# A change to a kernel

A Trainium2 kernel in Tile for eight cores. Each change is traced through the code before it is run; then its result is given, and at the end why.

## The inputs

From the reference program:

~~~python
kernel_name = 'mk_prb_d1_jaxref_r8_cf0fcd'
_drawn_inputs = setup_float32
def setup_float32(seed: int=0):
    np.random.seed(seed)
    _w = jnp.asarray
    def _L0_attn_setup():
        import jax, jax.numpy as jnp
        import numpy as np
        N_HEAD = 16
        NEG_INF = jnp.finfo(jnp.float32).min
        key = jax.random.key(0)
        k1, k2, k3, k4 = jax.random.split(key, 4)
        B, T, C = (4, 256, 128)
        x = jax.random.normal(k1, (B, T, C), dtype=jnp.float32)
        w_attn = jax.random.normal(k2, (C, 3 * C), dtype=jnp.float32) * C ** (-0.5)
        w_proj = jax.random.normal(k3, (C, C), dtype=jnp.float32) * C ** (-0.5)
        decay_raw = jax.random.normal(k4, (N_HEAD,), dtype=jnp.float32)
        return {'x': x, 'w_attn': w_attn, 'w_proj': w_proj, 'decay_raw': decay_raw}
    _L0_attn_in = _L0_attn_setup()
    def _L0_ffn_setup():
        import jax, jax.numpy as jnp
        import numpy as np
        B, T, D = (2, 256, 128)
        E, DFF, TOPK = (8, 512, 2)
        TEMPERATURE = 1.0
        key = jax.random.key(0)
        k_x, k_w1, k_w2, k_r = jax.random.split(key, 4)
        x = jax.random.normal(k_x, (B, T, D), dtype=jnp.float32)
        W1 = jax.random.normal(k_w1, (E, DFF, D), dtype=jnp.float32) * 0.02
        W2 = jax.random.normal(k_w2, (E, D, DFF), dtype=jnp.float32) * 0.02
        Wr = jax.random.normal(k_r, (E, D), dtype=jnp.float32) * 0.02
        return {'x': x, 'W1': W1, 'W2': W2, 'Wr': Wr}
    _L0_ffn_in = _L0_ffn_setup()
    _d = {'L0_attn_x': _L0_attn_in['x'], 'L0_attn_w_attn': _L0_attn_in['w_attn'], 'L0_attn_w_proj': _L0_attn_in['w_proj'], 'L0_attn_decay_raw': _L0_attn_in['decay_raw'], 'L0_ffn_W1': _L0_ffn_in['W1'], 'L0_ffn_W2': _L0_ffn_in['W2'], 'L0_ffn_Wr': _L0_ffn_in['Wr']}
    _x0 = _d['L0_attn_x']
    _d['L0_attn_x'] = jax.random.normal(jax.random.fold_in(jax.random.key(0), 1), (8, 512, 128), dtype=_x0.dtype)
    del _x0
    return _d
def setup_float32(seed=0):
    import zlib
    import numpy as np
    out = dict(_drawn_inputs(seed))
    spreads = {}
    factors = {}
    for name, (base, spread) in spreads.items():
        noise = np.random.default_rng([zlib.crc32(name.encode()), seed]).standard_normal(out[name].shape)
        drawn = base * np.exp(spread * noise) if base else spread * noise
        out[name] = jnp.asarray(drawn.astype(out[name].dtype))
    for name, factor in factors.items():
        out[name] = (out[name] * factor).astype(out[name].dtype)
    return out
def setup_inputs():
    return {k: jnp.asarray(v).astype(jnp.bfloat16) for k, v in setup_float32(0).items()}
~~~

## The kernel

This version passes the check below.

~~~python
from contextlib import ExitStack
import concourse.bass as bass
import concourse.tile as tile
from concourse import mybir
from concourse.libnrt import PhysicalAddress, get_dma_mask_from_physical, logical_to_physical_core_id
from concourse.masks import make_identity
F32 = mybir.dt.float32
BF16 = mybir.dt.bfloat16
ACT = mybir.ActivationFunctionType
ALU = mybir.AluOpType
AX = mybir.AxisListType
GROUP = [list(range(8))]
POOL, DVE, ACTE, PE = mybir.EngineType.Pool, mybir.EngineType.DVE, mybir.EngineType.Activation, mybir.EngineType.PE
CAP = 112
def input_shard_spec():
    all8 = ("core_a", "core_b", "hbm")
    return {
        "L0_attn_x": (all8, None, None),
        "L0_ffn_W1": (all8, None, None),
        "L0_ffn_W2": (all8, None, None),
        "L0_attn_decay_raw": (all8,),
    }
def kernel(tc, ins, outs):
    nc = tc.nc
    x_d, wa_d, wp_d = ins["L0_attn_x"], ins["L0_attn_w_attn"], ins["L0_attn_w_proj"]
    dec_d, w1_d, w2_d, wr_d = ins["L0_attn_decay_raw"], ins["L0_ffn_W1"], ins["L0_ffn_W2"], ins["L0_ffn_Wr"]
    out_d = outs[0]
    SCALE = float(8 ** -0.5)
    with tc.sbuf_pool(name="const", bufs=1) as cp, \
         tc.sbuf_pool(name="work", bufs=3) as wk, \
         tc.psum_pool(name="big", bufs=2) as pbig, \
         tc.psum_pool(name="acc", bufs=2) as pacc, \
         tc.psum_pool(name="yps", bufs=1) as pyp, \
         tc.tile_pool(name="dram", bufs=1, space=bass.MemoryType.DRAM) as dp, \
         tc.manual_schedule(engines={POOL, DVE, ACTE, PE}):
        nc.scalar.preload_act_table_set("natural_log_exp_and_others")
        x = cp.tile([128, 4, 128], BF16, name="x")
        nc.sync.dma_start(out=x[:], in_=x_d[0].rearrange("(p t) d -> p t d", t=4))
        dec = cp.tile([128, 2], BF16, name="dec")
        nc.scalar.dma_start(out=dec[:], in_=dec_d[:].unsqueeze(0).to_broadcast([128, 2]))
        wa = cp.tile([128, 384], BF16, name="wa")
        nc.sync.dma_start(out=wa[:], in_=wa_d[:, :])
        w1 = cp.tile([128, 4, 128], BF16, name="w1")
        nc.sync.dma_start(out=w1[:], in_=w1_d[0].rearrange("(t p) d -> p t d", p=128))
        w2 = cp.tile([128, 512], BF16, name="w2")
        nc.sync.dma_start(out=w2[:], in_=w2_d[0])
        wr = cp.tile([8, 128], BF16, name="wr")
        nc.sync.dma_start(out=wr[:], in_=wr_d[:, :])
        wp = cp.tile([128, 128], BF16, name="wp")
        nc.sync.dma_start(out=wp[:], in_=wp_d[:, :])
        zero = cp.tile([128, 512], BF16, name="zero")
        nc.gpsimd.memset(zero[:], 0.0)
        ypt = [pyp.tile([128, 512], F32, name=f"yp{i}") for i in range(2)]
        yp = [y[:, 0:288].rearrange("p (a h d) -> p a h d", a=2, h=16) for y in ypt]
        def warm(n):
            for _ in range(n):
                nc.tensor.matmul(ypt[1][:, 288:512], zero[:, 0:128], zero[:, 0:224], start=True, stop=True)
        warm(16)
        dist = cp.tile([128, 512], F32, name="dist")
        nc.gpsimd.iota(dist[:], pattern=[[1, 512]], base=0, channel_multiplier=-1,
                       allow_small_or_imprecise_dtypes=True)
        ident = cp.tile([128, 128], BF16, name="ident")
        make_identity(nc, ident[:])
        hmask = cp.tile([128, 16], F32, name="hmask")
        nc.gpsimd.memset(hmask[:], 1.0)
        nc.gpsimd.affine_select(out=hmask[:], in_=hmask[:], compare_op=ALU.is_ge, fill=0.0, base=0,
                                pattern=[[-8, 16]], channel_multiplier=1)
        nc.gpsimd.affine_select(out=hmask[:], in_=hmask[:], compare_op=ALU.is_ge, fill=0.0, base=7,
                                pattern=[[8, 16]], channel_multiplier=-1)
        ones = cp.tile([128, 128], BF16, name="ones")
        nc.gpsimd.memset(ones[:], 1.0)
        tri = cp.tile([128, 128], BF16, name="tri")
        nc.gpsimd.affine_select(out=tri[:], in_=ones[:], compare_op=ALU.is_ge, fill=0.0, base=0,
                                pattern=[[1, 128]], channel_multiplier=-1)
        va = cp.tile([128, 4, 16, 9], BF16, name="va")
        nc.gpsimd.memset(va[:], 1.0)
        iot = cp.tile([128, 8, CAP], BF16, name="iot")
        nc.gpsimd.iota(iot[:], pattern=[[0, 8], [1, CAP]], base=1, channel_multiplier=0, allow_small_or_imprecise_dtypes=True)
        iop = cp.tile([128, 1], F32, name="iop")
        nc.gpsimd.iota(iop[:], pattern=[[0, 1]], base=1, channel_multiplier=1, allow_small_or_imprecise_dtypes=True)
        nc.vector.tensor_scalar(dist[:], dist[:], 0.0, None, op0=ALU.max)
        lg = cp.tile([128, 512], F32, name="lg")
        nc.scalar.activation(lg[:], dist[:], ACT.Ln, bias=1.0)
        sp = cp.tile([128, 2], F32, name="sp")
        sp2 = cp.tile([128, 2], F32, name="sp2")
        sp3 = cp.tile([128, 2], F32, name="sp3")
        dcy = cp.tile([128, 2], F32, name="dcy")
        tmine = [cp.tile([128, 512], BF16, name=f"tmine{j}") for j in range(2)]
        toep = [cp.tile([128, 8, 512], BF16, name=f"toep{j}") for j in range(2)]
        wmine = cp.tile([128, 1024], BF16, name="wmine")
        wall = cp.tile([128, 8, 1024], BF16, name="wall")
        every = cp.tile([128, 8, 512], BF16, name="every")
        st = cp.tile([128, 4, 6], F32, name="st")
        mv = cp.tile([128, 4, 2], F32, name="mv")
        ve = cp.tile([128, 4], F32, name="ve")
        lnv = cp.tile([128, 4], F32, name="lnv")
        rstd = cp.tile([128, 4], F32, name="rstd")
        xn = cp.tile([128, 4, 128], BF16, name="xn")
        for i in range(2):
            for t in (2 * i, 2 * i + 1):
                nc.vector.bn_stats(st[:, t, :], x[:, t, :])
            for t in (2 * i, 2 * i + 1):
                nc.vector.bn_aggr(mv[:, t, :], st[:, t, :])
            hs = slice(2 * i, 2 * i + 2)
            nc.vector.tensor_scalar(ve[:, hs], mv[:, hs, 1], 1e-5, None, op0=ALU.add)
            nc.scalar.activation(lnv[:, hs], ve[:, hs], ACT.Ln)
            nc.scalar.activation(rstd[:, hs], lnv[:, hs], ACT.Exp, scale=-0.5)
        nc.vector.scalar_tensor_tensor(sp[:], dec[:], -1.0, dec[:], op0=ALU.mult, op1=ALU.min)
        nc.scalar.activation(sp2[:], sp[:], ACT.Exp)
        nc.scalar.activation(sp3[:], sp2[:], ACT.Ln, bias=1.0)
        for t in range(4):
            nc.vector.tensor_scalar(xn[:, t, :], x[:, t, :], mv[:, t, 0:1], rstd[:, t:t + 1],
                                    op0=ALU.subtract, op1=ALU.mult)
        nc.vector.scalar_tensor_tensor(dcy[:], dec[:], 0.0, sp3[:], op0=ALU.max, op1=ALU.add)
        def decay_table(j):
            u = wk.tile([128, 512], F32, name="u")
            nc.scalar.activation(u[:], lg[:], ACT.Ln, bias=1.0, scale=dcy[:, j:j + 1])
            nc.scalar.activation(tmine[j][:], u[:], ACT.Exp, scale=-1.0)
            nc.gpsimd.affine_select(out=tmine[j][:, 0:128], in_=tmine[j][:, 0:128],
                                    compare_op=ALU.is_ge, fill=0.0, base=0,
                                    pattern=[[1, 128]], channel_multiplier=-1)
        comm = ExitStack()
        cc = comm.enter_context(tc.collective(replica_groups=GROUP, shared_outs=[toep[0][:], toep[1][:], wall[:]], sems=3))
        inc = []
        def share(dst, src):
            inc.append(cc.remote_dma_broadcast_einops(dst[:], src[:], remote_sem=cc.sems[len(inc)], repeat="R p f -> S p R f"))
        decay_table(0)
        share(toep[0], tmine[0])
        decay_table(1)
        share(toep[1], tmine[1])
        pt = pacc.tile([128, 1024], BF16, name="acc")
        for f in range(4):
            nc.tensor.transpose(pt[:, f * 128:(f + 1) * 128], w1[:, f, :], ident[:])
        for f in range(4):
            nc.tensor.transpose(pt[:, 512 + f * 128:512 + (f + 1) * 128], w2[:, f * 128:(f + 1) * 128], ident[:])
        wrT = cp.tile([128, 8], BF16, name="wrT")
        pw = pbig.tile([128, 8], BF16, name="big")
        nc.tensor.transpose(pw[:], wr[:], ident[0:8, 0:8])
        nc.scalar.copy(wrT[:], pw[:])
        warm(6)
        pxt = pacc.tile([128, 512], BF16, name="acc")
        for t in range(4):
            nc.tensor.transpose(pxt[:, t * 128:(t + 1) * 128], xn[:, t, :], ident[:])
        xnT = cp.tile([128, 512], BF16, name="xnT")
        nc.vector.tensor_copy(xnT[:].rearrange("d (p t) -> d t p", t=4), pxt[:].rearrange("d (t p) -> d t p", t=4))
        xnT4 = xnT[:].rearrange("d (p t) -> d t p", t=4)
        warm(4)
        psk = pbig.tile([128, 512], F32, name="big")
        psq = pbig.tile([128, 512], F32, name="big")
        nc.tensor.matmul(psk[:], wa[:, 128:256], xnT[:], start=True, stop=True)
        nc.tensor.matmul(psq[:], wa[:, 0:128], xnT[:], start=True, stop=True)
        kT = cp.tile([128, 512], BF16, name="kT")
        nc.vector.tensor_copy(kT[:], psk[:])
        qT = cp.tile([128, 512], BF16, name="qT")
        nc.scalar.copy(qT[:], psq[:])
        lgt = cp.tile([128, 4, 8], F32, name="lgt")
        plg = pacc.tile([128, 4, 8], F32, name="acc")
        for t in range(4):
            nc.tensor.matmul(plg[:, t, :], xnT4[:, t, :], wrT[:], start=True, stop=True)
        nc.scalar.copy(lgt[:], plg[:])
        nc.scalar.copy(wmine[:], pt[:])
        share(wall, wmine)
        nc.gpsimd.memset(every[:], 0.0)
        warm(4)
        heads = [2 * i + j for j in range(2) for i in range(8)]
        km = {}
        def mask_k(n, m=1):
            for h in heads[n:n + m]:
                km[h] = cp.tile([128, 512], BF16, name=f"km{h}")
                nc.vector.tensor_scalar(km[h][:], kT[:], hmask[:, h:h + 1], None, op0=ALU.mult)
        mask_k(0, 2)
        SH = {}
        e_of, p_of = {}, {}
        def score(q, n):
            hs = heads[4 * q:4 * q + 4]
            s = pbig.tile([128, 2, 512], F32, name="big")
            if n < 4:
                for jj in range(2):
                    h = hs[2 * (n // 2) + jj]
                    if n % 2 == 0:
                        nc.tensor.matmul(s[:, jj, :], km[h][:, 0:128], qT[:], start=True, stop=True)
                    else:
                        nc.tensor.matmul(s[:, jj, 0:384], km[h][:, 128:256], qT[:, 128:512], start=True, stop=True)
                        nc.tensor.matmul(s[:, jj, 384:512], km[h][:, 384:512], qT[:, 384:512], start=True, stop=True)
            else:
                for jj in range(4):
                    nc.tensor.matmul(s[:, jj // 2, (jj % 2) * 256:(jj % 2) * 256 + 256], km[hs[jj]][:, 256:384],
                                     qT[:, 256:512], start=True, stop=True)
            e = wk.tile([128, 2, 512], BF16, name="e", bufs=12)
            nc.scalar.activation(e[:], s[:], ACT.Exp, scale=SCALE)
            e_of[q, n] = e
        def weigh(q, n, eng=None):
            eng = eng or (nc.gpsimd if (q, n) in on_pool else nc.vector)
            tp = toep[q // 2]
            e = e_of[q, n]
            p = wk.tile([128, 2, 512], BF16, name="p", bufs=12)
            p_of[q, n] = p
            i0 = 4 * (q % 2) + 2 * (n // 2)
            if n == 4:
                i0 = 4 * (q % 2)
                eng.tensor_tensor(p[:].rearrange("p a (b c) -> p (a b) c", b=2), e[:].rearrange("p a (b c) -> p (a b) c", b=2),
                                        tp[:, i0:i0 + 4, 0:256], op=ALU.mult)
            elif n % 2 == 0:
                eng.tensor_tensor(p[:], e[:], tp[:, i0:i0 + 2, :], op=ALU.mult)
            else:
                eng.tensor_tensor(p[:, :, 0:384], e[:, :, 0:384], tp[:, i0:i0 + 2, 0:384], op=ALU.mult)
                eng.tensor_tensor(p[:, :, 384:512], e[:, :, 384:512], tp[:, i0:i0 + 2, 0:128], op=ALU.mult)
        def attend(q, i):
            h = heads[4 * q + i]
            pa, pb, pc = p_of[q, 2 * (i // 2)], p_of[q, 2 * (i // 2) + 1], p_of[q, 4]
            jj = i % 2
            for qt in range(4):
                for ki in range(qt + 1):
                    d = (qt - ki) * 128
                    if ki == 0:
                        lt = pa[:, jj, d:d + 128]
                    elif ki == 1:
                        lt = pb[:, jj, d:d + 128]
                    elif ki == 2:
                        lt = pc[:, i // 2, (i % 2) * 256 + d:(i % 2) * 256 + d + 128]
                    else:
                        lt = pb[:, jj, 384:512]
                    nc.tensor.matmul(yp[qt // 2][:, qt % 2, h, :], lt, va[:, ki, h, :], start=(ki == 0), stop=(ki == qt))
        def v_proj():
            pv = pacc.tile([128, 4, 128], F32, name="acc")
            for t in range(4):
                nc.tensor.matmul(pv[:, t, :], xnT[:, t * 128:(t + 1) * 128], wa[:, 256:384], start=True, stop=True)
            nc.vector.tensor_copy(va[:, :, :, 0:8], pv[:].rearrange("p t (h d) -> p t h d", h=16))
        mk = cp.tile([128, 4, 8], BF16, name="mk")
        gate = cp.tile([128, 4, 8], BF16, name="gate")
        posm = cp.tile([128, 4, 8], BF16, name="posm")
        G = [cp.tile([128, 8, CAP], BF16, name=f"G{t}") for t in range(4)]
        GT = cp.tile([128, 4, 8, 128], BF16, name="GT")
        posb = cp.tile([128, 4, 8, 128], BF16, name="posb")
        xg = [cp.tile([128, 8, CAP], BF16, name=f"xg{q}") for q in range(2)]
        gsl = cp.tile([128, 2, 8], F32, name="gsl")
        pos_d = dp.tile([32, 128], BF16, name="pos_d")
        def route_top2():
            m8 = cp.tile([128, 4, 8], F32, name="m8")
            for t in range(4):
                nc.vector.max(m8[:, t, :], lgt[:, t, :])
            el = cp.tile([128, 4, 8], F32, name="el")
            nc.vector.tensor_tensor(mk[:], lgt[:], m8[:, :, 1:2].to_broadcast([128, 4, 8]), op=ALU.is_ge)
            nc.vector.tensor_tensor(el[:], lgt[:], m8[:, :, 0:1].to_broadcast([128, 4, 8]), op=ALU.subtract)
            SH["el"] = el
        def route_pos():
            pp = pacc.tile([128, 2, 2, 8], F32, name="acc")
            nc.tensor.matmul(pp[:].rearrange("p q t e -> p (q t e)"), tri[:], mk[:].rearrange("p t e -> p (t e)"), start=True, stop=False)
            nc.tensor.matmul(pp[:, :, 1, :], ones[:], mk[:].rearrange("p (q t) e -> p q t e", q=2)[:, :, 0, :], start=False, stop=True)
            nc.vector.tensor_tensor(posm[:], pp[:].rearrange("p q t e -> p (q t) e"), mk[:], op=ALU.mult)
            ptp = pacc.tile([32, 128], BF16, name="acc")
            nc.tensor.transpose(ptp[:], posm[:].rearrange("p t e -> p (t e)"), ident[:])
            pst = cp.tile([32, 128], BF16, name="pst")
            nc.vector.tensor_copy(pst[:], ptp[:])
            nc.sync.dma_start(out=pos_d[:], in_=pst[:])
            nc.sync.dma_start(out=posb[0:CAP].rearrange("p t e k -> p (t e k)"),
                              in_=pos_d[:].rearrange("a b -> (a b)").unsqueeze(0).to_broadcast([CAP, 4096]))
        def route_gate():
            el = SH["el"]
            ee = cp.tile([128, 4, 8], F32, name="ee")
            nc.scalar.activation(ee[:], el[:], ACT.Exp)
            nc.vector.tensor_tensor(ee[:], ee[:], mk[:], op=ALU.mult)
            gs = cp.tile([128, 4], F32, name="gs")
            nc.vector.reduce_sum(gs[:], ee[:], axis=AX.X)
            gr = cp.tile([128, 4], F32, name="gr")
            nc.vector.reciprocal(gr[:], gs[:])
            nc.vector.tensor_tensor(gate[:], ee[:], gr[:].unsqueeze(2).to_broadcast([128, 4, 8]), op=ALU.mult)
        pose = [cp.tile([128, 8, CAP], BF16, name=f"pose{t}") for t in range(4)]
        def spread(t):
            nc.gpsimd.tensor_copy(pose[t][:], posm[:, t, :].unsqueeze(2).to_broadcast([128, 8, CAP]))
        def make_g(t):
            nc.vector.tensor_tensor(G[t][:], iot[:], pose[t][:], op=ALU.is_equal)
        def make_gt(t):
            nc.vector.tensor_scalar(GT[0:CAP, t], posb[0:CAP, t], iop[0:CAP, 0:1], None, op0=ALU.is_equal)
        def gather(q, half):
            pg = pacc.tile([128, 4, CAP], F32, name="acc")
            for k in range(2):
                t = 2 * q + k
                nc.tensor.matmul(pg[:], xn[:, t, :], G[t][:, 4 * half:4 * half + 4, :], start=(k == 0), stop=(k == 1))
            nc.vector.tensor_copy(xg[q][:, 4 * half:4 * half + 4, :], pg[:])
        def slot_gates():
            pgs = pacc.tile([CAP, 2, 8], F32, name="acc")
            for q in range(2):
                for e in range(8):
                    for k in range(2):
                        t = 2 * q + k
                        nc.tensor.matmul(pgs[:, q, e:e + 1], G[t][:, e, :], gate[:, t, e:e + 1], start=(k == 0), stop=(k == 1))
            nc.vector.tensor_copy(gsl[0:CAP], pgs[:])
        steps = [(q, n) for q in range(4) for n in range(5)]
        on_pool = {(1, 0), (1, 2), (2, 0), (2, 2), (3, 0)}
        M = lambda n: (lambda: mask_k(n))
        W = lambda q, n: (lambda: weigh(q, n))
        plan = {
            0: [M(2), M(3), v_proj, route_top2, M(4), route_pos, M(5), M(6)],
            1: [M(7), route_gate, W(0, 0), lambda: [spread(t) for t in range(4)]],
            2: [W(0, 1)],
            3: [W(0, 2), lambda: make_g(0)],
            4: [W(0, 3), lambda: make_g(1), M(8)],
            5: [W(0, 4), M(9), lambda: make_g(2)],
            6: [W(1, 0), lambda: cc.wait_inc(cc.sems[1], inc[1], acquire=[toep[1][:]]), M(10), lambda: make_g(3)],
            7: [W(1, 1), M(11)],
            8: [W(1, 2), M(12)],
            9: [W(1, 3), M(13)],
            10: [W(1, 4), M(14), lambda: gather(0, 0)],
            11: [W(2, 0), M(15), lambda: gather(0, 1)],
            12: [W(2, 1)],
            13: [W(2, 2), lambda: cc.wait_inc(cc.sems[2], inc[2], acquire=[wall[:]])],
            14: [W(2, 3), lambda: gather(1, 0)],
            15: [W(2, 4), lambda: gather(1, 1)],
            16: [W(3, 0)],
            17: [W(3, 1), slot_gates],
            18: [W(3, 2)],
            19: [W(3, 3), W(3, 4)],
        }
        cc.wait_inc(cc.sems[0], inc[0], acquire=[toep[0][:]])
        for i, (q, n) in enumerate(steps):
            score(q, n)
            for f in plan.get(i, []):
                f()
            if i >= 7 and (i - 7) % 5 < 4:
                attend((i - 7) // 5, (i - 7) % 5)
        comm.close()
        units = [(q, i) for q in range(2) for i in range(4)]
        h_of, y_of = {}, {}
        def up(u):
            q, i = units[u]
            ph = pbig.tile([128, 2, 512], F32, name="big")
            for k in range(2):
                e = 2 * i + k
                for f in range(4):
                    nc.tensor.matmul(ph[:, k, f * CAP:(f + 1) * CAP], wall[:, e, f * 128:(f + 1) * 128], xg[q][:, e, :], start=True, stop=True)
            ht = wk.tile([128, 2, 4 * CAP], BF16, name="ht")
            nc.scalar.activation(ht[:], ph[:, :, 0:4 * CAP], ACT.Silu)
            h_of[u] = ht
        def down(u):
            q, i = units[u]
            py = pacc.tile([128, 2, 128], F32, name="acc")
            for k in range(2):
                e = 2 * i + k
                for f in range(4):
                    nc.tensor.matmul(py[0:CAP, k, :], h_of[u][:, k, f * CAP:(f + 1) * CAP],
                                     wall[:, e, 512 + f * 128:512 + (f + 1) * 128], start=(f == 0), stop=(f == 3))
            ys = wk.tile([128, 2, 128], BF16, name="ys")
            nc.vector.tensor_tensor(ys[0:CAP], py[0:CAP], gsl[0:CAP, q, 2 * i:2 * i + 2].unsqueeze(2).to_broadcast([CAP, 2, 128]), op=ALU.mult)
            y_of[u] = ys
        up(0)
        attend(2, 3)
        for i in range(4):
            attend(3, i)
        up(1)
        for t in range(2):
            make_gt(t)
        yn = cp.tile([128, 4, 16, 8], BF16, name="yn")
        rl = cp.tile([128, 4, 16], F32, name="rl")
        for i in range(2):
            nc.vector.reciprocal(rl[:, 2 * i:2 * i + 2, :], yp[i][:, :, :, 8])
            for k in range(2):
                t = 2 * i + k
                nc.vector.tensor_tensor(yn[:, t], yp[i][:, k, :, 0:8], rl[:, t, :].unsqueeze(2).to_broadcast([128, 16, 8]), op=ALU.mult)
        down(0)
        pyt = pacc.tile([128, 512], BF16, name="acc")
        for t in range(4):
            nc.tensor.transpose(pyt[:, t * 128:(t + 1) * 128], yn[:, t].rearrange("p h d -> p (h d)"), ident[:])
        ynT = cp.tile([128, 512], BF16, name="ynT")
        nc.vector.tensor_copy(ynT[:], pyt[:])
        pf = pyp.tile([128, 4, 128], F32, name="yp0")
        nc.tensor.matmul(pf[:].rearrange("p t d -> p (t d)"), ident[:], x[:].rearrange("p t d -> p (t d)"), start=True, stop=False, skip_group_check=True)
        up(2)
        down(1)
        for t in range(4):
            nc.tensor.matmul(pf[:, t, :], ynT[:].rearrange("c (p t) -> c t p", t=4)[:, t, :], wp[:], start=False, stop=False, skip_group_check=True)
        def combine(u):
            q, i = units[u]
            for k in range(2):
                e = 2 * i + k
                for t in (2 * q, 2 * q + 1):
                    nc.tensor.matmul(pf[:, t, :], GT[0:CAP, t, e, :], y_of[u][0:CAP, k, :], start=False, stop=(e == 7), skip_group_check=True)
        combine(0)
        for t in range(2, 4):
            make_gt(t)
        for u in range(2, 8):
            if u + 1 < 8:
                up(u + 1)
            down(u)
            combine(u - 1)
        combine(7)
        omine = cp.tile([128, 4, 128], BF16, name="omine")
        nc.vector.tensor_copy(omine[:], pf[:])
        with tc.collective(replica_groups=GROUP, shared_outs=[every[:]], sems=1) as cc:
            for arm in tc.SwitchCoreId([mybir.EngineType.Pool]):
                rank = arm.logical % 8
                base = arm.logical - rank
                phys = [logical_to_physical_core_id(base % 128 + r, arm.node_id_4 & 1, trn_type="TRN2") for r in range(8)]
                masks = [get_dma_mask_from_physical(phys[r], phys[0]) for r in range(8)]
                if rank:
                    to = PhysicalAddress.from_phys(phys[0])
                    cc.remote_dma(every[:, rank, :], omine[:].rearrange("p t d -> p (t d)"), remote_sem=cc.sems[0],
                                  pid=to.pnc, routing_id=to.rid, dma_engine_mask=masks[rank])
                else:
                    cc.wait_entry_barrier(synchronizes=[every[:]])
                    cc.wait_inc(cc.sems[0], sum(bin(m).count("1") for m in masks[1:]), acquire=[every[:, 1:, :]])
        nc.scalar.dma_start(out=out_d[0].rearrange("(p t) d -> p (t d)", t=4), in_=omine[:].rearrange("p t d -> p (t d)"))
        nc.sync.dma_start(out=out_d[1:8].rearrange("b (p t) d -> p b (t d)", t=4), in_=every[:, 1:, :])
~~~

## The check

Each version is built for the chip and then run in the instruction-level simulator with its race detector on. The run must end, and the outputs must be finite and agree with the reference within bounds. A version can fail by a data race, a semaphore race, a deadlock, NaN or inf, wrong values, a read of memory that it has not written, or a refusal by the build. The simulator fills memory that was never written with NaN and refuses most reads of bytes that still belong to an earlier tile. Tile gives a tile its slot at its first write; tiles of one tag take their slots in the order in which the code first writes them, while other ready work may be reordered; a deadlock over slots is found when the kernel is built. The race detector takes semaphore waits and drains, with what follows from them, as order. Queue order serves between TensorE's matmuls and transposes, except in the row-tile case below; on another engine it does not order a compute instruction's write after an earlier compute instruction's read, whatever the distance. It also counts as data races, when nothing orders them, two engines on one PSUM bank and 32-partition quadrant, reads included; two matmuls from different row tiles of one tiling mode into one bank and quadrant; and two Pool instructions in which different Q7 cores both read or both write the same 16 partitions, the cores being counted from each operand's start partition. A wait on an engine's compute instruction covers its earlier compute instructions. Most reads of SBUF or PSUM bytes last written under another tensor's name are refused, padding included.

## Change 1, to the kernel above

~~~diff
--- before.py
+++ after.py
@@ -36,8 +36,9 @@
         nc.scalar.preload_act_table_set("natural_log_exp_and_others")
         x = cp.tile([128, 4, 128], BF16, name="x")
         nc.sync.dma_start(out=x[:], in_=x_d[0].rearrange("(p t) d -> p t d", t=4))
-        dec = cp.tile([128, 2], BF16, name="dec")
-        nc.scalar.dma_start(out=dec[:], in_=dec_d[:].unsqueeze(0).to_broadcast([128, 2]))
+        dec = cp.tile([128, 1], BF16, name="dec")
+        for j in range(2):
+            nc.scalar.dma_start(out=dec[64 * j:64 * j + 64, :], in_=dec_d[j:j + 1].unsqueeze(0).to_broadcast([64, 1]))
         wa = cp.tile([128, 384], BF16, name="wa")
         nc.sync.dma_start(out=wa[:], in_=wa_d[:, :])
         w1 = cp.tile([128, 4, 128], BF16, name="w1")
@@ -48,7 +49,7 @@
         nc.sync.dma_start(out=wr[:], in_=wr_d[:, :])
         wp = cp.tile([128, 128], BF16, name="wp")
         nc.sync.dma_start(out=wp[:], in_=wp_d[:, :])
-        zero = cp.tile([128, 512], BF16, name="zero")
+        zero = cp.tile([128, 256], BF16, name="zero")
         nc.gpsimd.memset(zero[:], 0.0)
         ypt = [pyp.tile([128, 512], F32, name=f"yp{i}") for i in range(2)]
         yp = [y[:, 0:288].rearrange("p (a h d) -> p a h d", a=2, h=16) for y in ypt]
@@ -59,6 +60,9 @@
         dist = cp.tile([128, 512], F32, name="dist")
         nc.gpsimd.iota(dist[:], pattern=[[1, 512]], base=0, channel_multiplier=-1,
                        allow_small_or_imprecise_dtypes=True)
+        half = cp.tile([128, 1], F32, name="half")
+        nc.vector.memset(half[0:64, :], 0.0)
+        nc.vector.memset(half[64:128, :], 64.0)
         ident = cp.tile([128, 128], BF16, name="ident")
         make_identity(nc, ident[:])
         hmask = cp.tile([128, 16], F32, name="hmask")
@@ -72,21 +76,31 @@
         tri = cp.tile([128, 128], BF16, name="tri")
         nc.gpsimd.affine_select(out=tri[:], in_=ones[:], compare_op=ALU.is_ge, fill=0.0, base=0,
                                 pattern=[[1, 128]], channel_multiplier=-1)
-        va = cp.tile([128, 4, 16, 9], BF16, name="va")
-        nc.gpsimd.memset(va[:], 1.0)
+        caus = cp.tile([128, 64], BF16, name="caus")
+        for j in range(2):
+            nc.vector.tensor_copy(caus[64 * j:64 * j + 64, :], tri[64 * j:64 * j + 64, 64 * j:64 * j + 64])
+        va = cp.tile([128, 8, 8, 18], BF16, name="va")
+        nc.gpsimd.memset(va[:], 0.0)
+        nc.gpsimd.memset(va[0:64, :, :, 8:9], 1.0)
+        nc.gpsimd.memset(va[64:128, :, :, 17:18], 1.0)
         iot = cp.tile([128, 8, CAP], BF16, name="iot")
         nc.gpsimd.iota(iot[:], pattern=[[0, 8], [1, CAP]], base=1, channel_multiplier=0, allow_small_or_imprecise_dtypes=True)
         iop = cp.tile([128, 1], F32, name="iop")
         nc.gpsimd.iota(iop[:], pattern=[[0, 1]], base=1, channel_multiplier=1, allow_small_or_imprecise_dtypes=True)
-        nc.vector.tensor_scalar(dist[:], dist[:], 0.0, None, op0=ALU.max)
+        NP = 3
+        pbuf = [[cp.tile([128, 2, 512 - 64 * kb + 64 * (kb % 2)], BF16, name=f"p{kb}_{b}") for kb in range(8)] for b in range(NP)]
+        for b in range(NP):
+            for kb in (1, 3, 5, 7):
+                nc.gpsimd.memset(pbuf[b][kb][:, :, 0:64], 0.0)
+        nc.vector.tensor_scalar(dist[:], dist[:], half[:, 0:1], 0.0, op0=ALU.add, op1=ALU.max)
         lg = cp.tile([128, 512], F32, name="lg")
         nc.scalar.activation(lg[:], dist[:], ACT.Ln, bias=1.0)
-        sp = cp.tile([128, 2], F32, name="sp")
-        sp2 = cp.tile([128, 2], F32, name="sp2")
-        sp3 = cp.tile([128, 2], F32, name="sp3")
-        dcy = cp.tile([128, 2], F32, name="dcy")
-        tmine = [cp.tile([128, 512], BF16, name=f"tmine{j}") for j in range(2)]
-        toep = [cp.tile([128, 8, 512], BF16, name=f"toep{j}") for j in range(2)]
+        sp = cp.tile([128, 1], F32, name="sp")
+        sp2 = cp.tile([128, 1], F32, name="sp2")
+        sp3 = cp.tile([128, 1], F32, name="sp3")
+        dcy = cp.tile([128, 1], F32, name="dcy")
+        tmine = cp.tile([128, 512], BF16, name="tmine")
+        toep = cp.tile([128, 8, 512], BF16, name="toep")
         wmine = cp.tile([128, 1024], BF16, name="wmine")
         wall = cp.tile([128, 8, 1024], BF16, name="wall")
         every = cp.tile([128, 8, 512], BF16, name="every")
@@ -112,31 +126,26 @@
             nc.vector.tensor_scalar(xn[:, t, :], x[:, t, :], mv[:, t, 0:1], rstd[:, t:t + 1],
                                     op0=ALU.subtract, op1=ALU.mult)
         nc.vector.scalar_tensor_tensor(dcy[:], dec[:], 0.0, sp3[:], op0=ALU.max, op1=ALU.add)
-        def decay_table(j):
-            u = wk.tile([128, 512], F32, name="u")
-            nc.scalar.activation(u[:], lg[:], ACT.Ln, bias=1.0, scale=dcy[:, j:j + 1])
-            nc.scalar.activation(tmine[j][:], u[:], ACT.Exp, scale=-1.0)
-            nc.gpsimd.affine_select(out=tmine[j][:, 0:128], in_=tmine[j][:, 0:128],
-                                    compare_op=ALU.is_ge, fill=0.0, base=0,
-                                    pattern=[[1, 128]], channel_multiplier=-1)
         comm = ExitStack()
-        cc = comm.enter_context(tc.collective(replica_groups=GROUP, shared_outs=[toep[0][:], toep[1][:], wall[:]], sems=3))
+        cc = comm.enter_context(tc.collective(replica_groups=GROUP, shared_outs=[toep[:], wall[:]], sems=2))
         inc = []
         def share(dst, src):
             inc.append(cc.remote_dma_broadcast_einops(dst[:], src[:], remote_sem=cc.sems[len(inc)], repeat="R p f -> S p R f"))
-        decay_table(0)
-        share(toep[0], tmine[0])
-        decay_table(1)
-        share(toep[1], tmine[1])
-        pt = pacc.tile([128, 1024], BF16, name="acc")
+        u = cp.tile([128, 512], F32, name="u")
+        nc.scalar.activation(u[:], lg[:], ACT.Ln, bias=1.0, scale=dcy[:, 0:1])
+        nc.scalar.activation(tmine[:], u[:], ACT.Exp, scale=-1.0)
+        nc.gpsimd.tensor_tensor(tmine[:, 0:64], tmine[:, 0:64], caus[:], op=ALU.mult)
+        share(toep, tmine)
+        nc.gpsimd.memset(every[:], 0.0)
+        pt = pbig.tile([128, 1024], BF16, name="big")
         for f in range(4):
             nc.tensor.transpose(pt[:, f * 128:(f + 1) * 128], w1[:, f, :], ident[:])
         for f in range(4):
             nc.tensor.transpose(pt[:, 512 + f * 128:512 + (f + 1) * 128], w2[:, f * 128:(f + 1) * 128], ident[:])
         wrT = cp.tile([128, 8], BF16, name="wrT")
-        pw = pbig.tile([128, 8], BF16, name="big")
+        pw = pacc.tile([128, 8], BF16, name="acc")
         nc.tensor.transpose(pw[:], wr[:], ident[0:8, 0:8])
-        nc.scalar.copy(wrT[:], pw[:])
+        nc.vector.tensor_copy(wrT[:], pw[:])
         warm(6)
         pxt = pacc.tile([128, 512], BF16, name="acc")
         for t in range(4):
@@ -145,7 +154,7 @@
         nc.vector.tensor_copy(xnT[:].rearrange("d (p t) -> d t p", t=4), pxt[:].rearrange("d (t p) -> d t p", t=4))
         xnT4 = xnT[:].rearrange("d (p t) -> d t p", t=4)
         warm(4)
-        psk = pbig.tile([128, 512], F32, name="big")
+        psk = pacc.tile([128, 512], F32, name="acc")
         psq = pbig.tile([128, 512], F32, name="big")
         nc.tensor.matmul(psk[:], wa[:, 128:256], xnT[:], start=True, stop=True)
         nc.tensor.matmul(psq[:], wa[:, 0:128], xnT[:], start=True, stop=True)
@@ -158,74 +167,59 @@
         for t in range(4):
             nc.tensor.matmul(plg[:, t, :], xnT4[:, t, :], wrT[:], start=True, stop=True)
         nc.scalar.copy(lgt[:], plg[:])
-        nc.scalar.copy(wmine[:], pt[:])
-        share(wall, wmine)
-        nc.gpsimd.memset(every[:], 0.0)
         warm(4)
-        heads = [2 * i + j for j in range(2) for i in range(8)]
-        km = {}
-        def mask_k(n, m=1):
-            for h in heads[n:n + m]:
-                km[h] = cp.tile([128, 512], BF16, name=f"km{h}")
-                nc.vector.tensor_scalar(km[h][:], kT[:], hmask[:, h:h + 1], None, op0=ALU.mult)
-        mask_k(0, 2)
+        kmp = [cp.tile([128, 8, 2, 64], BF16, name=f"km{g}") for g in range(8)]
+        def mask_k(h, m=1):
+            for i in range(h, h + m):
+                nc.vector.tensor_scalar(kmp[i // 2][:, :, i % 2, :], kT[:].rearrange("c (b k) -> c b k", b=8), hmask[:, i:i + 1], None, op0=ALU.mult)
+        mask_k(0, 4)
         SH = {}
-        e_of, p_of = {}, {}
-        def score(q, n):
-            hs = heads[4 * q:4 * q + 4]
+        blocks = [[0], [1, 7], [2, 6], [3, 5], [4]]
+        e_of = {}
+        def score(g, n):
             s = pbig.tile([128, 2, 512], F32, name="big")
-            if n < 4:
-                for jj in range(2):
-                    h = hs[2 * (n // 2) + jj]
-                    if n % 2 == 0:
-                        nc.tensor.matmul(s[:, jj, :], km[h][:, 0:128], qT[:], start=True, stop=True)
-                    else:
-                        nc.tensor.matmul(s[:, jj, 0:384], km[h][:, 128:256], qT[:, 128:512], start=True, stop=True)
-                        nc.tensor.matmul(s[:, jj, 384:512], km[h][:, 384:512], qT[:, 384:512], start=True, stop=True)
-            else:
-                for jj in range(4):
-                    nc.tensor.matmul(s[:, jj // 2, (jj % 2) * 256:(jj % 2) * 256 + 256], km[hs[jj]][:, 256:384],
-                                     qT[:, 256:512], start=True, stop=True)
+            if n == 4:
+                s = s[:, 0, :].rearrange("p (a c) -> p a c", a=2)
             e = wk.tile([128, 2, 512], BF16, name="e", bufs=12)
-            nc.scalar.activation(e[:], s[:], ACT.Exp, scale=SCALE)
-            e_of[q, n] = e
-        def weigh(q, n, eng=None):
-            eng = eng or (nc.gpsimd if (q, n) in on_pool else nc.vector)
-            tp = toep[q // 2]
-            e = e_of[q, n]
-            p = wk.tile([128, 2, 512], BF16, name="p", bufs=12)
-            p_of[q, n] = p
-            i0 = 4 * (q % 2) + 2 * (n // 2)
             if n == 4:
-                i0 = 4 * (q % 2)
-                eng.tensor_tensor(p[:].rearrange("p a (b c) -> p (a b) c", b=2), e[:].rearrange("p a (b c) -> p (a b) c", b=2),
-                                        tp[:, i0:i0 + 4, 0:256], op=ALU.mult)
-            elif n % 2 == 0:
-                eng.tensor_tensor(p[:], e[:], tp[:, i0:i0 + 2, :], op=ALU.mult)
-            else:
-                eng.tensor_tensor(p[:, :, 0:384], e[:, :, 0:384], tp[:, i0:i0 + 2, 0:384], op=ALU.mult)
-                eng.tensor_tensor(p[:, :, 384:512], e[:, :, 384:512], tp[:, i0:i0 + 2, 0:128], op=ALU.mult)
-        def attend(q, i):
-            h = heads[4 * q + i]
-            pa, pb, pc = p_of[q, 2 * (i // 2)], p_of[q, 2 * (i // 2) + 1], p_of[q, 4]
-            jj = i % 2
-            for qt in range(4):
-                for ki in range(qt + 1):
-                    d = (qt - ki) * 128
-                    if ki == 0:
-                        lt = pa[:, jj, d:d + 128]
-                    elif ki == 1:
-                        lt = pb[:, jj, d:d + 128]
-                    elif ki == 2:
-                        lt = pc[:, i // 2, (i % 2) * 256 + d:(i % 2) * 256 + d + 128]
-                    else:
-                        lt = pb[:, jj, 384:512]
-                    nc.tensor.matmul(yp[qt // 2][:, qt % 2, h, :], lt, va[:, ki, h, :], start=(ki == 0), stop=(ki == qt))
+                e = e[:, 0, :].rearrange("p (a c) -> p a c", a=2)
+            e_of[g, n] = e
+            for a in range(2):
+                c = 0
+                for kb in blocks[n]:
+                    w = 512 - 64 * kb
+                    nc.tensor.matmul(s[:, a, c:c + w], kmp[2 * g + a][:, kb].rearrange("c a k -> c (a k)"), qT[:, 64 * kb:512], start=True, stop=True)
+                    c += w
+            nc.scalar.activation(e, s, ACT.Exp, scale=SCALE)
+        def weigh(g, n):
+            eng = nc.gpsimd if (g, n) in on_pool else nc.vector
+            c = 0
+            for kb in blocks[n]:
+                w, z = 512 - 64 * kb, 64 * (kb % 2)
+                eng.tensor_tensor(pbuf[g % NP][kb][:, :, z:z + w], e_of[g, n][:, :, c:c + w], toep[:, 2 * g:2 * g + 2, 0:w], op=ALU.mult)
+                c += w
+        def attend(g, a, qts):
+            pr = 2 * g + a
+            for qt in qts:
+                for kb in range(2 * qt + 2):
+                    d = 128 * qt - 64 * kb + 64 * (kb % 2)
+                    nc.tensor.matmul(yp[qt // 2][:, qt % 2, 2 * pr:2 * pr + 2, :].rearrange("p h d -> p (h d)"), pbuf[g % NP][kb][:, a, d:d + 128],
+                                     va[:, kb, pr, :], start=(kb == 0), stop=(kb == 2 * qt + 1))
+        def attend_part(g, i):
+            attend(g, i // 2, (0, 1, 2) if i % 2 == 0 else (3,))
+        xd = cp.tile([128, 8, 2, 64], BF16, name="xd")
         def v_proj():
-            pv = pacc.tile([128, 4, 128], F32, name="acc")
-            for t in range(4):
-                nc.tensor.matmul(pv[:, t, :], xnT[:, t * 128:(t + 1) * 128], wa[:, 256:384], start=True, stop=True)
-            nc.vector.tensor_copy(va[:, :, :, 0:8], pv[:].rearrange("p t (h d) -> p t h d", h=16))
+            for j in range(2):
+                nc.vector.tensor_copy(xd[:, :, j, :], xnT[:].rearrange("d (b k) -> d b k", b=8))
+            for i in range(2):
+                pv = pacc.tile([128, 4, 8, 2, 8], F32, name="acc")
+                for k in range(4):
+                    kb = 4 * i + k
+                    nc.tensor.matmul(pv[:, k].rearrange("p a b c -> p (a b c)"),
+                                     xd[:, kb].rearrange("d a k -> d (a k)"),
+                                     wa[:, 256:384], start=True, stop=True)
+                for j in range(2):
+                    nc.vector.tensor_copy(va[64 * j:64 * j + 64, 4 * i:4 * i + 4, :, 9 * j:9 * j + 8], pv[64 * j:64 * j + 64, :, :, j, :])
         mk = cp.tile([128, 4, 8], BF16, name="mk")
         gate = cp.tile([128, 4, 8], BF16, name="gate")
         posm = cp.tile([128, 4, 8], BF16, name="posm")
@@ -288,23 +282,26 @@
             nc.vector.tensor_copy(gsl[0:CAP], pgs[:])
         steps = [(q, n) for q in range(4) for n in range(5)]
         on_pool = {(1, 0), (1, 2), (2, 0), (2, 2), (3, 0)}
-        M = lambda n: (lambda: mask_k(n))
+        M = lambda h: (lambda: mask_k(h))
         W = lambda q, n: (lambda: weigh(q, n))
+        score(0, 0)
+        nc.vector.tensor_copy(wmine[:], pt[:])
+        share(wall, wmine)
+        cc.wait_inc(cc.sems[0], inc[0], acquire=[toep[:]])
         plan = {
-            0: [M(2), M(3), v_proj, route_top2, M(4), route_pos, M(5), M(6)],
-            1: [M(7), route_gate, W(0, 0), lambda: [spread(t) for t in range(4)]],
-            2: [W(0, 1)],
-            3: [W(0, 2), lambda: make_g(0)],
-            4: [W(0, 3), lambda: make_g(1), M(8)],
-            5: [W(0, 4), M(9), lambda: make_g(2)],
-            6: [W(1, 0), lambda: cc.wait_inc(cc.sems[1], inc[1], acquire=[toep[1][:]]), M(10), lambda: make_g(3)],
-            7: [W(1, 1), M(11)],
-            8: [W(1, 2), M(12)],
-            9: [W(1, 3), M(13)],
-            10: [W(1, 4), M(14), lambda: gather(0, 0)],
-            11: [W(2, 0), M(15), lambda: gather(0, 1)],
-            12: [W(2, 1)],
-            13: [W(2, 2), lambda: cc.wait_inc(cc.sems[2], inc[2], acquire=[wall[:]])],
+            1: [v_proj, route_top2],
+            2: [route_pos, W(0, 0), lambda: [spread(t) for t in range(4)], M(4), M(5)],
+            3: [W(0, 1), M(6), M(7)],
+            4: [W(0, 2), W(0, 3), lambda: make_g(0)],
+            5: [W(0, 4), lambda: make_g(1), M(8)],
+            6: [W(1, 0), M(9), lambda: make_g(2), route_gate],
+            7: [W(1, 1), M(10), lambda: make_g(3)],
+            8: [W(1, 2), M(11)],
+            9: [W(1, 3), M(12)],
+            10: [W(1, 4), M(13), lambda: gather(0, 0)],
+            11: [W(2, 0), M(14), lambda: gather(0, 1)],
+            12: [W(2, 1), M(15)],
+            13: [W(2, 2), lambda: cc.wait_inc(cc.sems[1], inc[1], acquire=[wall[:]])],
             14: [W(2, 3), lambda: gather(1, 0)],
             15: [W(2, 4), lambda: gather(1, 1)],
             16: [W(3, 0)],
@@ -312,13 +309,16 @@
             18: [W(3, 2)],
             19: [W(3, 3), W(3, 4)],
         }
-        cc.wait_inc(cc.sems[0], inc[0], acquire=[toep[0][:]])
+        LAG, parts = 8, []
         for i, (q, n) in enumerate(steps):
-            score(q, n)
+            if i:
+                score(q, n)
             for f in plan.get(i, []):
                 f()
-            if i >= 7 and (i - 7) % 5 < 4:
-                attend((i - 7) // 5, (i - 7) % 5)
+            if n < 4:
+                parts.append((q, n))
+            if i >= LAG and i % 5 != 4:
+                attend_part(*parts.pop(0))
         comm.close()
         units = [(q, i) for q in range(2) for i in range(4)]
         h_of, y_of = {}, {}
@@ -344,9 +344,8 @@
             nc.vector.tensor_tensor(ys[0:CAP], py[0:CAP], gsl[0:CAP, q, 2 * i:2 * i + 2].unsqueeze(2).to_broadcast([CAP, 2, 128]), op=ALU.mult)
             y_of[u] = ys
         up(0)
-        attend(2, 3)
-        for i in range(4):
-            attend(3, i)
+        for a in parts:
+            attend_part(*a)
         up(1)
         for t in range(2):
             make_gt(t)
~~~

### Trace

1. Hunks in order.
 - `dec` becomes [128,1], filled by two 64-partition broadcast DMAs.
 - `zero` shrinks to 256 columns.
 - `half` is new: two DVE memsets.
 - `caus` is new: two DVE copies from `tri`.
 - `va` becomes [128,8,8,18]: a full Pool memset plus two half-partition Pool memsets.
 - `pbuf` is new: three sets of eight tiles, with Pool memsets of the pads.
 - `dist` gains `half`; `sp`..`dcy` narrow to one column; `tmine` and `toep` become one tile each.
 - The collective goes to `sems=2`; the `every` memset moves up.
 - `pt` moves to tag `big`; `pw` and `psk` move to `acc`.
 - `kmp`, `score`, `weigh`, `attend` and `v_proj` work on head pairs and 64-key blocks.
 - `score(0, 0)`, the `wmine` copy and `share(wall, wmine)` precede a new plan; attends are queued through `parts`.

2. Decay table. Each core holds two entries of `dec_d`; j=0 fills partitions 0-63 and j=1 fills 64-127. `dist` is c-p, and `half` adds 64 on the upper half, so each half holds c-k with k = p mod 64. `tri[64:128, 64:128]` holds c>=k, so `caus` is right on both halves. `toep[:, r]` is then the pair (2r, 2r+1). The `warm` calls read `zero[:, 0:224]`, within 256.

3. Do the score widths fit? n=0 gives 512; n=1 gives 448+64; n=2 gives 384+128; n=3 gives 320+192. n=4 gives two pieces of 256 in one 512-column bank. A second `start=True` in that bank clears bits and not data, as the Trainium skill's PSUM page states, so finished pieces survive. `e_of[g, n][:, :, c:c + w]` reads only what was written.

4. `attend` indices. Block kb holds query q at column q-64kb+z. For qt=0, kb=1, d = 0-64+64 = 0: the columns are 64 zeros, then queries 64-127. For qt=3, kb=7, d = 384-448+64 = 0 and the end is 128, the tile's width. For qt=3, kb=0, d=384 and the end is 512. The pads are written by `nc.gpsimd.memset(pbuf[b][kb][:, :, 0:64], 0.0)`, and `weigh` starts at z, so they stay zero.

5. Mask timing. `score(0,*)` needs heads 0-3, from `mask_k(0, 4)`. `score(1,0)` at i=5 needs heads 4-7, written in steps 2 and 3. `score(2,0)` at i=10 needs 8-11, written in steps 5 to 8. `score(3,0)` at i=15 needs 12-15, written in steps 9 to 12. All are earlier in the code.

6. Attend timing. Pops happen at i=8, 10, 11, 12 for g=0, then 13, 15, 16, 17 for g=1, then 18 for (2,0). W(0,4) is in step 5, W(1,4) in 10, W(2,4) in 15. The rest run after `up(0)`. `pbuf[0]` is rewritten for g=3 from step 16, after the last g=0 attend at i=12; Tile tracks that write after read on the same tile.

7. Could the slots of `big` lock? The first writes are `pt`, `psq`, then s of (0,0). The reader that frees `pt` is `nc.vector.tensor_copy(wmine[:], pt[:])`, which comes after `score(0, 0)`. The scheduler takes slots from a free pool, and `psq` is freed by `nc.scalar.copy(qT[:], psq[:])`, which comes earlier. So s takes that slot, and s of (0,1) can take `pt`'s after the copy. The copy waits for nothing that comes from toep, so no cycle forms. Banks: 2x2 for `big`, 2 for `acc`, 2 for `yps`, eight in all.

8. `v_proj`. `xd` doubles each 64-key block, so `pv` has the same keys on both halves. The copies put head 2pr in columns 0-7 of partitions 0-63 and head 2pr+1 in columns 9-16 of partitions 64-127. Columns 8 and 17 are the ones, and the rest is zero. Eighteen contiguous columns of `yp` receive both heads. `start=(kb == 0)` groups run one after another, so none loses an open sum.

9. Space. One `pbuf` set is 2048+2048+1536+1536+1024+1024+512+512 = 10240 bytes, so three are 30720, against 24576 for the removed `p` tiles. `va` adds 1152 and `xd` 2048. One `toep` tile saves 8192 and the three `u` buffers become one. The total falls.

10. Semaphores. `inc[0]` pairs with `sems[0]` for `toep`, and `inc[1]` with `sems[1]` for `wall`; the `wall` wait moves to index 1 in step 13. The first toep reads, W(0,0), follow the wait on `sems[0]`. The early `every` memset stays before the second collective.

11. New Pool operands. `nc.gpsimd.memset(va[64:128, :, :, 17:18], 1.0)` is the first Pool instruction here with a nonzero start partition. Counted from the operand's start, cores 0-3 write partitions 64-127. `nc.gpsimd.memset(va[:], 0.0)` two instructions earlier has cores 4-7 write those partitions. Is that pair ordered? The bytes overlap, so Tile sees a write after a write and may place a wait; that pair can close.

12. The same instruction against its successor: `nc.gpsimd.iota(iot[:], ...)` writes all 128 partitions, cores 4-7 taking 64-127. It touches another tile, so no byte dependency joins the two and no printed line waits between them. `iop` and the `pbuf` pad memsets follow in the same way. The Trainium skill's GPSIMD page says consecutive Pool instructions are no barrier between Q7 cores: a core starts its next share while others still write. Core 4 can therefore be in the iota while core 0 still writes partitions 64-79 of `va`. Under the check's rule this is two Pool instructions in which different cores write the same 16 partitions, unordered. Whether the builder adds a wait for this pair is not shown.

13. Remaining operands. `nc.scalar.activation(e, s, ...)` passes whole tiles for n<4 instead of `[:]`; whether they are accepted is not printed. Weighs on Pool use SBUF only and start at partition 0. The half-partition DVE accesses start at 64 with matching starts, so they are legal.

14. Weighing. The arithmetic, slots, semaphores and space hold. What remains is the Pool memset starting at partition 64 beside full-width Pool writes, with no dependency to carry a wait. It comes early, on every schedule that keeps this Pool order, ahead of any numeric comparison. The forecast is a data race there; a wait supplied by the builder would turn it into a pass.

Verdict before the run: it fails with a data race (chance of passing: 42 in 100).

### Result

The version passed the check.

## Why change 1 passed

A near version read memory that it had not written, or went out of bounds:

~~~text
concourse.bass_interp.WorkerFailure: Worker process crashed during simulation: 1 (exit code 1), 2 (exit code 1), 3 (exit code 1), 4 (exit code 1), 5 (exit code 1), 6 (exit code 1), 7 (exit code 1), 8 (exit code 1)
Worker 1 raised RuntimeError: Attempt to read data for sbuf tensor km1_313 (id: 71) accessed memory that's uninitialized
(The other workers' errors are in this exception's `raised`, and on stderr.)
~~~

From that version to this one:

~~~diff
--- before.py
+++ after.py
@@ -173,5 +173,5 @@
             for i in range(h, h + m):
                 nc.vector.tensor_scalar(kmp[i // 2][:, :, i % 2, :], kT[:].rearrange("c (b k) -> c b k", b=8), hmask[:, i:i + 1], None, op0=ALU.mult)
-        mask_k(0, 2)
+        mask_k(0, 4)
         SH = {}
         blocks = [[0], [1, 7], [2, 6], [3, 5], [4]]
@@ -286,5 +286,4 @@
         W = lambda q, n: (lambda: weigh(q, n))
         score(0, 0)
-        mask_k(2, 2)
         nc.vector.tensor_copy(wmine[:], pt[:])
         share(wall, wmine)
~~~

The easiest place to break is `score(0, 0)`, now issued before the plan. With g=0 it runs `kmp[2 * g + a]` for a=0 and a=1, so it reads the tiles of heads 0-1 and of heads 2-3. `mask_k` fills `kmp[i // 2][:, :, i % 2, :]`, one head at a time. `mask_k(0, 4)` therefore writes all of `kmp[0]` and `kmp[1]` before the first score matmul.

The near version had `mask_k(0, 2)` there and `mask_k(2, 2)` only after `score(0, 0)`, so `kmp[1]` had no earlier writer. Its message names `km1_313` as uninitialized, and `kmp[1]` is created with `name=f"km{g}"`, g=1. The deciding rule, from the check and that message, is that a read must follow its write in the code; Tile makes no later write serve an earlier read.

Later pairs are also written before they are read: heads 4-7 come in plan steps 2 and 3, before `score(1, 0)` at i=5, heads 8-11 by step 8, and heads 12-15 by step 12. The wait on `sems[0]` precedes the first weigh, and `pbuf[0]` is rewritten for g=3 from step 16, after the last g=0 attend at i=12.

The trace in hindsight. Step 12 went wrong. It took `nc.gpsimd.memset(va[64:128, :, :, 17:18], 1.0)` beside `nc.gpsimd.iota(iot[:], ...)` as an unordered pair on partitions 64-127. The core count was right, and the hazard is real on trn2, but the step itself said that a builder's wait was not shown. Step 14 then said "on every schedule that keeps this Pool order". The clean run means that the detector reported no such pair. The passing version has these instructions, so the named fault was not reported.

The printed code showed no fault there that was certain, so the forecast should not have rested on it. Step 5 did visit the real risk and closed it rightly with `mask_k(0, 4)`, but step 14 never named that read as the riskiest. Recounting the `pbuf` bytes, 10240 a set, and the `parts` pops confirms steps 6 and 9.

To carry over. When per-head tiles become tiles shared by a pair and the first score call moves ahead of the plan, list every tile that call reads and check that each half has a writer earlier in the code. A suspected Pool core overlap whose ordering is not printed should not be called certain.
